# A change to a kernel

A Trainium2 kernel in Tile for eight cores. Each change is traced through the code before it is run; then its result is given, and at the end why.

## The reference

~~~python
import numpy as np
import jax
import jax.numpy as jnp
def _softmax(x, axis=-1):
    return jax.nn.softmax(x, axis=axis)
def _gelu(x):
    return jax.nn.gelu(x, approximate=True)
def _silu(x):
    return jax.nn.silu(x)
def _sigmoid(x):
    return jax.nn.sigmoid(x)
def _layernorm(x, axis=-1, eps=1e-05):
    m = jnp.mean(x, axis=axis, keepdims=True)
    v = jnp.var(x, axis=axis, keepdims=True)
    return (x - m) / jnp.sqrt(v + eps)
def _scatter_add(tgt, idx, src, axis=0):
    return tgt.at[idx].add(src)
def _segment_sum(src, seg, n):
    return jax.ops.segment_sum(src, seg, n)
kernel_name = 'mk_prb_d1_jaxref_r4_0bb327'
def setup_float32(seed: int=0):
    np.random.seed(seed)
    _w = jnp.asarray
    def _L0_attn_setup():
        import jax, jax.numpy as jnp
        import numpy as np
        H = 16
        SEG = 512
        DIL = 8
        BLOCK_M = 64
        key = jax.random.key(0)
        k1, k2, k3 = jax.random.split(key, 3)
        B, M, D = (2, 2048, 256)
        x = jax.random.normal(k1, (B, M, D), dtype=jnp.float32)
        Wqkv = jax.random.normal(k2, (3 * D, D), dtype=jnp.float32) * 0.02
        Wout = jax.random.normal(k3, (D, D), dtype=jnp.float32) * 0.02
        return {'x': x, 'Wqkv': Wqkv, 'Wout': Wout}
    _L0_attn_in = _L0_attn_setup()
    def _L0_ffn_setup():
        import jax, jax.numpy as jnp
        import numpy as np
        HIDDEN = 256
        INTER = 1024
        key = jax.random.key(0)
        k1, k2, k3, k4, k5 = jax.random.split(key, 5)
        hidden_states = jax.random.normal(k1, (4, 512, HIDDEN), dtype=jnp.float32)
        W1 = jax.random.normal(k2, (HIDDEN, INTER), dtype=jnp.float32) * (1.0 / np.sqrt(HIDDEN))
        b1 = jax.random.normal(k3, (INTER,), dtype=jnp.float32) * 0.02
        W2 = jax.random.normal(k4, (INTER, HIDDEN), dtype=jnp.float32) * (1.0 / np.sqrt(INTER))
        b2 = jax.random.normal(k5, (HIDDEN,), dtype=jnp.float32) * 0.02
        return {'hidden_states': hidden_states, 'W1': W1, 'b1': b1, 'W2': W2, 'b2': b2}
    _L0_ffn_in = _L0_ffn_setup()
    _d = {'L0_attn_x': _L0_attn_in['x'], 'L0_attn_Wqkv': _L0_attn_in['Wqkv'], 'L0_attn_Wout': _L0_attn_in['Wout'], 'L0_ffn_W1': _L0_ffn_in['W1'], 'L0_ffn_b1': _L0_ffn_in['b1'], 'L0_ffn_W2': _L0_ffn_in['W2'], 'L0_ffn_b2': _L0_ffn_in['b2']}
    _x0 = _d['L0_attn_x']
    _d['L0_attn_x'] = jax.random.normal(jax.random.fold_in(jax.random.key(0), 1), (16, 1024, 256), dtype=_x0.dtype)
    del _x0
    return _d
def reference_float32(L0_attn_x, L0_attn_Wqkv, L0_attn_Wout, L0_ffn_W1, L0_ffn_b1, L0_ffn_W2, L0_ffn_b2):
    def _L0_attn_ref(x, Wqkv, Wout):
        import jax, jax.numpy as jnp
        import numpy as np
        H = 16
        SEG = 512
        DIL = 8
        BLOCK_M = 64
        B, M, D = x.shape
        hd = D // H
        scale = hd ** (-0.5)
        S = M // SEG
        Kn = SEG // DIL
        nb = SEG // BLOCK_M
        qkv = jnp.einsum('bmd,ed->bme', x, Wqkv).reshape(B, M, 3, H, hd)
        qkv = jnp.transpose(qkv, (2, 0, 3, 1, 4))
        q, k, v = (qkv[0] * scale, qkv[1], qkv[2])
        q4 = q.reshape(B, H, S, SEG, hd)
        k4 = k.reshape(B, H, S, SEG, hd)[:, :, :, ::DIL]
        v4 = v.reshape(B, H, S, SEG, hd)[:, :, :, ::DIL]
        scores = jnp.einsum('bhspd,bhskd->bhspk', q4, k4)
        scores = scores.reshape(B, H, S, nb, BLOCK_M, Kn)
        c = jnp.max(scores, axis=4, keepdims=True)
        w = jnp.exp(scores - c)
        den = jnp.sum(w, axis=-1) + 1e-10
        num = jnp.einsum('bhsnmk,bhskd->bhsnmd', w, v4)
        out = num / den[..., None]
        out = out.reshape(B, H, M, hd)
        out = jnp.transpose(out, (0, 2, 1, 3)).reshape(B, M, D)
        return jnp.einsum('bmd,ed->bme', out, Wout)
    def _L0_ffn_ref(hidden_states, W1, b1, W2, b2):
        import jax, jax.numpy as jnp
        import numpy as np
        HIDDEN = 256
        INTER = 1024
        h = jax.nn.relu(jnp.einsum('bsh,hi->bsi', hidden_states, W1) + b1)
        return jnp.einsum('bsi,ih->bsh', h, W2) + b2
    x = L0_attn_x
    xn = _layernorm(x, axis=-1)
    x = x + _L0_attn_ref(xn, L0_attn_Wqkv, L0_attn_Wout) + _L0_ffn_ref(xn, L0_ffn_W1, L0_ffn_b1, L0_ffn_W2, L0_ffn_b2)
    return x
_drawn_inputs = setup_float32
def setup_float32(seed=0):
    import zlib
    import numpy as np
    out = dict(_drawn_inputs(seed))
    spreads = {}
    factors = {'L0_attn_Wqkv': 5.357, 'L0_attn_Wout': 5.332, 'L0_ffn_b1': 4.93, 'L0_ffn_b2': 3.541}
    for name, (base, spread) in spreads.items():
        noise = np.random.default_rng([zlib.crc32(name.encode()), seed]).standard_normal(out[name].shape)
        drawn = base * np.exp(spread * noise) if base else spread * noise
        out[name] = jnp.asarray(drawn.astype(out[name].dtype))
    for name, factor in factors.items():
        out[name] = (out[name] * factor).astype(out[name].dtype)
    return out
def setup_inputs():
    return {k: jnp.asarray(v).astype(jnp.bfloat16) for k, v in setup_float32(0).items()}
def reference(**inputs):
    out = reference_float32(**{k: v.astype(jnp.float32) for k, v in inputs.items()})
    return jax.tree.map(lambda v: v.astype(jnp.bfloat16), out)
~~~

## The kernel

This version passes the check below.

~~~python
import numpy as np
import ml_dtypes
import concourse.bass as bass
import concourse.tile as tile
from concourse import mybir
from concourse.libnrt import ArmIdentity, get_dma_mask_from_physical
BF = mybir.dt.bfloat16
F32 = mybir.dt.float32
ACT = mybir.ActivationFunctionType
ALU = mybir.AluOpType
AX = mybir.AxisListType
NSEG = 4
NJ = 4
D = 256
INTER = 1024
PA = {ArmIdentity(k, n=128).logical: ArmIdentity(k, n=128).pa for k in range(128)}
ORDER = """
vbd:G warm:A bn_0_0:D bn_0_2:D rs_0_0:A xn_0_0:G wqt_1:P xn_0_1:D rs_0_2:A wqt_0:P xn_0_2:D
wqe_1:A xn_0_3:D bn_1_0:D xt_0:P wqe_0:A b1t:P xte_0:A bn_2_0:D b1e:A rs_1_0:A kk_0:P qq_0_0:P
kke_0:A xn_1_3:G f1_0_0:P qqe_0_0:A f1_0_3:P f1e_0_0:A xn_1_0:D f1_0_2:P xn_1_2:D xn_1_1:G
bn_3_0:D rs_2_0:A f1_0_7:P f1e_0_3:A sc_0_0_1:P f1e_0_2:A xn_2_3:G sc_0_0_0:P xt_1:P f1e_0_7:A
mx_0_0_0:D qq_0_1:P xte_1:A rd_2_1:G f1_0_5:P xn_2_0:G f1_0_6:P xn_2_1:D f1e_0_5:A mx_0_0_1:D
qq_1_1:P qqe_0_1:A f1_1_2:P xn_2_2:G f1e_0_6:A sb_0_0_0:D f1_1_7:P qqe_1_1:A f1_1_6:P f1e_1_2:A
rs_3_0:G sb_0_0_1:D xt_2:P f1e_1_6:A sc_0_1_1:P xte_2:A rd_1_0:G vv_1:P mx_0_1_1:D sc_0_1_0:P
rd_0_2:G vve_1:A kk_1:P f1_2_0:P f1e_1_7:A xn_3_1:G mx_0_1_0:D f1_1_1:P kke_1:A f1e_2_0:A kk_2:P
qq_1_0:P f1e_1_1:A sb_0_1_1:D rd_0_0:G f1_2_2:P qqe_1_0:A rd_2_0:G f1_2_1:P f1e_2_2:A sb_0_1_0:D
kb_1:G f1_0_1:P f1e_2_1:A qq_2_1:P xn_3_3:G ex_0_0_1:A f1e_0_1:D sc_1_0_0:P sc_1_0_1:P qqe_2_1:D
qq_2_0:P xn_3_2:G kke_2:A ex_0_0_0:A f1_1_0:P mx_1_0_1:D f1_0_4:P qqe_2_0:A rd_3_2:G f1_1_3:P
mx_1_0_0:D f1e_1_0:A xn_3_0:G f1_1_4:P f1e_0_4:A f1_2_5:P sb_1_0_1:D f1e_1_3:A kb_2:G f1_1_5:P
f1e_2_5:A xt_3:P rd_2_3:G sb_1_0_0:D f1e_1_5:A sc_1_1_0:P rd_1_3:G xte_3:A vv_0:P rd_1_2:G
vv_2:P mx_1_1_0:D sc_1_1_1:P vve_0:A rd_0_3:G ad_0_0:P vve_2:A an_0_0:P f1e_1_4:A rd_3_3:G
mx_1_1_1:D qq_3_0:P ln_0_0:A rd_3_0:G f1_3_5:P re_0_0:A sb_1_1_0:D rd_0_1:G f2_0_0:P ex_0_1_0:A
rd_1_1:G sb_1_1_1:D f2_0_1:P rd_3_1:G qqe_3_0:A ex_0_1_1:A rd_2_2:G kk_3:P nm_0_0:D sc_2_1_0:P
kke_3:A sc_2_1_1:P f1e_3_5:A mx_2_1_0:D ad_0_1:P kb_3:G an_0_1:P ln_0_1:A f2_0_2:P mx_2_1_1:D
re_0_1:A ex_1_1_1:A wot:P f2_0_3:P nm_0_1:D woe:A sb_2_1_1:D ex_1_1_0:A qq_3_1:P op_0_3:P
op_0_2:P sb_2_1_0:D qqe_3_1:A op_0_0:P op_0_1:P ex_1_0_0:A vv_3:P fi_0_1:D ad_1_1:P vve_3:A
sc_2_0_0:P fi_0_0:D ex_1_0_1:A sc_2_0_1:P f1_3_4:P mx_2_0_1:D f2_1_2:P ln_1_1:A f1e_3_4:A
mx_2_0_0:D f1_2_7:P ex_2_1_1:A f1_2_3:P sb_2_0_1:D f2_1_3:P f1e_2_3:A f1e_2_7:A sb_2_0_0:D
ad_1_0:P re_1_1:A an_1_1:P an_1_0:P ln_1_0:A sc_3_1_0:P nm_1_1:D re_1_0:A sc_3_1_1:P f1_2_6:P
mx_3_1_0:D ex_2_1_0:A f2_1_0:P ex_2_0_0:A nm_1_0:D f2_1_1:P mx_3_1_1:D f1e_2_6:A op_1_2:P
ex_2_0_1:A f1_3_3:P sb_3_1_0:D op_1_1:P op_1_3:P f1e_3_3:A f1_2_4:P fi_1_1:D op_1_0:P f1e_2_4:A
sb_3_1_1:D ad_2_1:P ad_2_0:P ln_2_1:A an_2_0:P sc_3_0_0:P ln_2_0:A fi_1_0:D sc_3_0_1:P an_2_1:P
re_2_0:A mx_3_0_1:D f2_2_0:P re_2_1:A ex_3_1_0:A nm_2_1:D f1_3_2:P f2_2_1:P nm_2_0:D ex_3_1_1:A
mx_3_0_0:D op_2_0:P f1e_3_2:A op_2_1:P f1_3_0:P fi_2_0:D f2_2_2:P f1e_3_0:A sb_3_0_1:D op_2_2:P
f2_2_3:P sb_3_0_0:D ex_3_0_1:A f1_3_6:P ex_3_0_0:A op_2_3:P f1_3_7:P fi_2_1:D f1e_3_6:A ad_3_0:P
f1e_3_7:D ad_3_1:P ln_3_0:A f1_3_1:P re_3_0:A an_3_1:P f1e_3_1:D ln_3_1:A an_3_0:P nm_3_0:D
re_3_1:A f2_3_2:P nm_3_1:D op_3_2:P f2_3_0:P fi_3_2:D op_3_0:P f2_3_1:P fi_3_0:D op_3_1:P
f2_3_3:P fi_3_1:D op_3_3:P fi_3_3:D
"""
PE_SUB = []
WARM = 8
def input_shard_spec():
    return {"L0_attn_x": (("core_a", "core_b", "hbm"), None, None)}
def kernel(tc, ins, outs):
    nc = tc.nc
    x, Wqkv, Wout = ins["L0_attn_x"], ins["L0_attn_Wqkv"], ins["L0_attn_Wout"]
    W1, b1, W2, b2 = ins["L0_ffn_W1"], ins["L0_ffn_b1"], ins["L0_ffn_W2"], ins["L0_ffn_b2"]
    out = outs[0]
    xv = x.rearrange("b t d -> (b t) d").rearrange("(s j p) d -> s p j d", s=NSEG, j=NJ, p=128)
    ov = out.rearrange("b t d -> (b t) d").rearrange(
        "(r s j p) d -> s j p r d", r=8, s=NSEG, j=NJ, p=128)
    ident_d = nc.inline_tensor(np.eye(128, dtype=ml_dtypes.bfloat16), name="ident_c")
    p = np.arange(128)
    mask_np = np.stack([((p // 16) % 2 == 0), ((p // 16) % 2 == 1)], axis=1).astype(np.float32)
    mask_d = nc.inline_tensor(mask_np, name="mask_c")
    with (
        tc.sbuf_pool(name="const", bufs=1) as cp,
        tc.sbuf_pool(name="persist", bufs=1) as pp,
        tc.sbuf_pool(name="work", bufs=2) as wp,
        tc.psum_pool(name="ps_sc", bufs=2) as ps_sc,
        tc.psum_pool(name="ps_p", bufs=4) as ps_p,
    ):
        xs = [pp.tile([128, NJ, D], BF, name=f"x{s}") for s in range(NSEG)]
        ident = cp.tile([128, 128], BF, name="ident")
        mask = cp.tile([128, 2], F32, name="mask")
        wqkv_raw = cp.tile([128, 6, D], BF, name="wqkv_raw")
        wout_raw = cp.tile([128, 2, D], BF, name="wout_raw")
        w1 = cp.tile([128, 2, INTER], BF, name="w1")
        w2 = cp.tile([128, 8, D], BF, name="w2")
        b1r = cp.tile([8, 128], BF, name="b1r")
        b2b = cp.tile([128, D], BF, name="b2b")
        wqkv_v = Wqkv.rearrange("(c p) d -> p c d", p=128)
        nc.sync.dma_start(out=xs[0][:, 0:2], in_=xv[0][:, 0:2])
        nc.scalar.dma_start(out=xs[0][:, 2:4], in_=xv[0][:, 2:4])
        nc.sync.dma_start(out=wqkv_raw[:], in_=wqkv_v)
        nc.scalar.dma_start(out=ident[:], in_=ident_d[:, :])
        nc.sync.dma_start(out=xs[1][:], in_=xv[1])
        nc.sync.dma_start(out=b1r[:], in_=b1.rearrange("(c p) -> c p", p=128))
        nc.sync.dma_start(out=mask[:], in_=mask_d[:, :])
        nc.sync.dma_start(out=w1[:], in_=W1.rearrange("(c p) i -> p c i", p=128))
        nc.sync.dma_start(out=xs[2][:], in_=xv[2])
        nc.sync.dma_start(out=xs[3][:], in_=xv[3])
        nc.sync.dma_start(out=wout_raw[:], in_=Wout.rearrange("(c p) d -> p c d", p=128))
        nc.sync.dma_start(out=w2[:], in_=W2.rearrange("(c p) d -> p c d", p=128))
        nc.sync.dma_start(out=b2b[:], in_=b2[:].partition_broadcast(128))
        vbd = pp.tile([128, NSEG, 8, 32], BF, name="vbd")
        wqkvT = cp.tile([128, 2, 3 * D], BF, name="wqkvT")
        woutT = cp.tile([128, 2, D], BF, name="woutT")
        b1T = cp.tile([128, 8], F32, name="b1T")
        rx = pp.tile([128, NSEG, 7, NJ, D], BF, name="rx")
        def per_seg(pool, shape, dt, name):
            return [pool.tile(shape, dt, name=f"{name}{s}") for s in range(NSEG)]
        sts = per_seg(pp, [128, NJ, 6], F32, "st")
        mvs = per_seg(pp, [128, NJ, 2], F32, "mv")
        lnvs = per_seg(pp, [128, NJ], F32, "lnv")
        rstds = per_seg(pp, [128, NJ], F32, "rstd")
        xns = per_seg(pp, [128, NJ, D], BF, "xn")
        xnTs = per_seg(pp, [128, 2, 512], BF, "xnT")
        qTs = per_seg(pp, [128, 2, 512], BF, "qT")
        kbds = per_seg(pp, [128, 2, 2, 64], BF, "kbd")
        xbs = per_seg(pp, [128, NJ, D], F32, "xb")
        hTs = per_seg(pp, [128, 8, 512], BF, "hT")
        atTs = qTs
        ofs = xns
        live = {}
        czs = [pp.tile([128, 4, 32], BF, name=f"cz{k}") for k in range(2)] if PE_SUB else []
        wz = xns[NSEG - 1][:].rearrange("p a b -> p (a b)")[:, 0:512]
        mhalf = cp.tile([128, NJ], F32, name="mhalf")
        eps_ln = cp.tile([128, 1], F32, name="eps_ln")
        eps_den = cp.tile([128, 1], F32, name="eps_den")
        onesbd = cp.tile([128, 32], BF, name="onesbd")
        ws = per_seg(pp, [128, 8, 512], BF, "w")
        sds = [pp.tile([128, 1024], BF, name=f"sd{k}") for k in range(4 if PE_SUB else 5)]
        sds.append(wqkv_raw[:].rearrange("p a b -> p (a b)")[:, 0:1024])
        n_sd = iter(range(1000))
        def wtile(s):
            return ws[s]
        E = mybir.EngineType
        by_letter = {"P": nc.tensor, "A": nc.scalar, "D": nc.vector, "G": nc.gpsimd}
        def bank(shape, dt):
            return ps_p.tile(shape, dt, name="p", tag="p")
        def copy(eng, dst, src):
            (nc.scalar.copy if eng is nc.scalar else nc.vector.tensor_copy)(dst, src)
        def xk(s, dc):
            return xnTs[s][:, dc].rearrange("p (k e) -> p k e", e=8)[:, :, 0]
        def u_warm(eng):
            nc.scalar.preload_act_table_set("natural_log_exp_and_others")
        def u_vbd(eng):
            nc.gpsimd.memset(vbd[:], 0.0)
            nc.gpsimd.memset(onesbd[:], 0.0)
            nc.gpsimd.memset(onesbd[0:64, 0:16], 1.0)
            nc.gpsimd.memset(onesbd[64:128, 16:32], 1.0)
            if PE_SUB:
                for cz in czs:
                    nc.gpsimd.memset(cz[:], 0.0)
        def u_wqt(eng, dc):
            pt = live["wq", dc] = bank([128, 768], BF)
            for ec in range(6):
                nc.tensor.transpose(pt[:, ec * 128:(ec + 1) * 128],
                                    wqkv_raw[:, ec, dc * 128:(dc + 1) * 128], ident[:])
        def u_wqe(eng, dc):
            copy(eng, wqkvT[:, dc, :], live["wq", dc][:])
        def u_b1t(eng):
            live["b1"] = bank([128, 8], BF)
            nc.tensor.transpose(live["b1"][:], b1r[:], ident[0:8, 0:8])
        def u_b1e(eng):
            copy(eng, b1T[:], live["b1"][:])
        def u_wot(eng):
            pt = live["wo"] = bank([128, 2, D], BF)
            for dc in range(2):
                for ec in range(2):
                    nc.tensor.transpose(pt[:, dc, ec * 128:(ec + 1) * 128],
                                        wout_raw[:, ec, dc * 128:(dc + 1) * 128], ident[:])
        def u_woe(eng):
            copy(eng, woutT[:], live["wo"][:])
        def u_bn(eng, s, a):
            b = a + 2 if s == 0 else NJ
            for j in range(a, b):
                nc.vector.bn_stats(sts[s][:, j, :], xs[s][:, j, :])
            for j in range(a, b):
                nc.vector.bn_aggr(mvs[s][:, j, :], sts[s][:, j, :])
        def u_rs(eng, s, a):
            b = a + 2 if s == 0 else NJ
            if eng is nc.scalar:
                nc.scalar.activation(lnvs[s][:, a:b], mvs[s][:, a:b, 1], ACT.Ln, bias=eps_ln[:])
                nc.scalar.activation(rstds[s][:, a:b], lnvs[s][:, a:b], ACT.Exp, scale=-0.5)
            else:
                nc.gpsimd.tensor_scalar(lnvs[s][:, a:b], mvs[s][:, a:b, 1], 1e-5, None, ALU.add)
                nc.gpsimd.tensor_tensor(rstds[s][:, a:b], lnvs[s][:, a:b], mhalf[:, a:b], ALU.pow)
        def u_xn(eng, s, j):
            eng.tensor_scalar(xns[s][:, j, :], xs[s][:, j, :], mvs[s][:, j, 0:1],
                              rstds[s][:, j:j + 1], ALU.subtract, ALU.mult)
        def u_rd(eng, s, j):
            nc.gpsimd.tensor_tensor(xbs[s][:, j, :], xs[s][:, j, :], b2b[:], ALU.add)
        def u_xt(eng, s):
            pt = live["xt", s] = bank([128, 2, 512], BF)
            for j in range(NJ):
                for dc in range(2):
                    nc.tensor.transpose(pt[:, dc, j * 128:(j + 1) * 128],
                                        xns[s][:, j, dc * 128:(dc + 1) * 128], ident[:])
        def u_xte(eng, s):
            copy(eng, xnTs[s][:], live["xt", s][:])
        def u_kk(eng, s):
            pk = live["kk", s] = bank([128, 2, 64], F32)
            for c in range(2):
                for dc in range(2):
                    nc.tensor.matmul(pk[:, c, :], wqkvT[:, dc, D + c * 128:D + (c + 1) * 128],
                                     xk(s, dc), start=(dc == 0), stop=(dc == 1))
        def u_kke(eng, s):
            pk = live["kk", s]
            if s > 0:
                kr = live["kr", s] = wp.tile([128, 2, 64], BF, name="kr")
                copy(eng, kr[:], pk[:])
                return
            for h2 in range(2):
                if eng is nc.scalar:
                    eng.activation(kbds[s][:, :, h2, :], pk[:], ACT.Copy, scale=mask[:, h2:h2 + 1])
                else:
                    eng.tensor_scalar(kbds[s][:, :, h2, :], pk[:], mask[:, h2:h2 + 1], None, ALU.mult)
        def u_kb(eng, s):
            nc.gpsimd.tensor_tensor(kbds[s][:], live["kr", s][:].unsqueeze(2).broadcast_to([128, 2, 2, 64]),
                                    mask[:].unsqueeze(1).unsqueeze(3).broadcast_to([128, 2, 2, 64]), ALU.mult)
        def u_qq(eng, s, c):
            pq = live["qq", s, c] = bank([128, 512], F32)
            for dc in range(2):
                nc.tensor.matmul(pq[:], wqkvT[:, dc, c * 128:(c + 1) * 128], xnTs[s][:, dc, :],
                                 start=(dc == 0), stop=(dc == 1))
        def u_qqe(eng, s, c):
            copy(eng, qTs[s][:, c, :], live["qq", s, c][:])
        def u_vv(eng, s):
            pv = live["vv", s] = bank([128, 8, 32], F32)
            for dc in range(2):
                for h2 in range(2):
                    nc.tensor.matmul(pv[64 * h2:64 * h2 + 64].rearrange("p a b -> p (a b)"), xk(s, dc),
                                     wqkvT[:, dc, 2 * D:3 * D], start=(dc == 0), stop=(dc == 1))
        def u_vve(eng, s):
            pv = live["vv", s]
            copy(eng, vbd[0:64, s, :, 0:16], pv[0:64, :, 0:16])
            copy(eng, vbd[64:128, s, :, 16:32], pv[64:128, :, 16:32])
        def blocks(sc):
            return sc[:].rearrange("p h (n m) -> p (h n) m", m=64)
        def u_sc(eng, s, c, h):
            sc = live["sc", s, c, h] = ps_sc.tile([128, 2, 512], F32, name="sc")
            for k in range(2):
                rows = slice(64 * h + 32 * k, 64 * h + 32 * k + 32)
                nc.tensor.matmul(sc[:, k, :], kbds[s][rows, c].rearrange("p a b -> p (a b)"),
                                 qTs[s][rows, c, :], start=True, stop=(s, c, h) not in PE_SUB)
        def u_mx(eng, s, c, h):
            if (s, c, h) in PE_SUB:
                cm = live["mx", s, c, h] = czs[PE_SUB.index((s, c, h)) % 2]
                dst = cm[:, 2 * h:2 * h + 2, 0:8]
                src = live["sc", s, c, h][:].rearrange("p h (n m) -> p h n m", m=64)
            else:
                cm = live["mx", s, c, h] = wp.tile([128, 16], F32, name="cm", bufs=4)
                dst, src = cm[:], blocks(live["sc", s, c, h])
            nc.vector.tensor_reduce(dst, src, AX.X, ALU.max)
        def u_ct(eng, s, c, h):
            pt = live["ct", s, c, h] = bank([128, 128], BF)
            nc.tensor.transpose(pt[:], live["mx", s, c, h][:].rearrange("p a b -> p (a b)"), ident[:])
        def u_cte(eng, s, c, h):
            cT = live["cT", s, c, h] = wp.tile([128, 128], BF, name="cT", bufs=2)
            rows = slice(64 * h, 64 * h + 64)
            copy(eng, cT[rows, :], live["ct", s, c, h][rows, :])
        def u_cs(eng, s, c, h):
            for k in range(2):
                rows = slice(64 * h + 32 * k, 64 * h + 32 * k + 32)
                nc.tensor.matmul(live["sc", s, c, h][:, k, :], live["cT", s, c, h][rows, :], ind[rows, :],
                                 start=False, stop=True)
        def u_sb(eng, s, c, h):
            sd = live["sb", s, c, h] = sds[next(n_sd) % len(sds)]
            nc.vector.tensor_tensor(sd[:, 0:1024].rearrange("p (n m) -> p n m", m=64), blocks(live["sc", s, c, h]),
                                    live["mx", s, c, h][:].unsqueeze(2).broadcast_to([128, 16, 64]),
                                    ALU.subtract)
        def u_ex(eng, s, c, h):
            g = c * 4 + 2 * h
            src = (live["sc", s, c, h][:].rearrange("p k m -> p (k m)") if (s, c, h) in PE_SUB
                   else live["sb", s, c, h][:, 0:1024])
            nc.scalar.activation(wtile(s)[:, g:g + 2, :].rearrange("p a b -> p (a b)"), src, ACT.Exp, scale=0.25)
        def u_an(eng, s, c):
            pn = live["an", s, c] = bank([128, 512], F32)
            for k in range(4):
                nc.tensor.matmul(pn[32 * k:32 * k + 32, :], vbd[:, s, 4 * c + k, :], wtile(s)[:, 4 * c + k, :],
                                 start=True, stop=True)
        def u_ad(eng, s, c):
            pd = live["ad", s, c] = bank([128, 512], F32)
            for k in range(4):
                nc.tensor.matmul(pd[32 * k:32 * k + 32, :], onesbd[:], wtile(s)[:, 4 * c + k, :],
                                 start=True, stop=True)
        def u_ln(eng, s, c):
            rec = live["re", s, c] = wp.tile([128, 512], F32, name="rec", bufs=3)
            nc.scalar.activation(rec[:], live["ad", s, c][:], ACT.Ln, bias=eps_den[:])
        def u_re(eng, s, c):
            rec = live["re", s, c]
            nc.scalar.activation(rec[:], rec[:], ACT.Exp, scale=-1.0)
        def u_nm(eng, s, c):
            nc.vector.tensor_tensor(atTs[s][:, c, :], live["an", s, c][:], live["re", s, c][:], ALU.mult)
        def u_f1(eng, s, i):
            ph = live["f1", s, i] = bank([128, 512], F32)
            for dc in range(2):
                nc.tensor.matmul(ph[:], w1[:, dc, i * 128:(i + 1) * 128], xnTs[s][:, dc, :],
                                 start=(dc == 0), stop=(dc == 1))
        def u_f1e(eng, s, i):
            ph = live["f1", s, i]
            if eng is nc.scalar:
                eng.activation(hTs[s][:, i, :], ph[:], ACT.Relu, bias=b1T[:, i:i + 1])
            else:
                eng.tensor_scalar(hTs[s][:, i, :], ph[:], b1T[:, i:i + 1], 0.0, ALU.add, ALU.max)
        def po(s, j):
            if s == NSEG - 1:
                return live["po", s, j // 2][:, j % 2, 0:D]
            return live["po", s, j // 2][:, j % 2, :]
        def u_f2(eng, s, j):
            if j % 2 == 0:
                live["po", s, j // 2] = (ps_sc.tile([128, 2, 512], F32, name="sc") if s == NSEG - 1
                                         else bank([128, 2, D], F32))
            for i in range(8):
                nc.tensor.matmul(po(s, j), hTs[s][:, i, j * 128:(j + 1) * 128], w2[:, i, :],
                                 start=(i == 0 and (s == NSEG - 1 or j % 2 == 0)), stop=False)
        def u_op(eng, s, j):
            last = s == NSEG - 1 or live.setdefault(("op", s, j // 2), j) != j
            for dc in range(2):
                nc.tensor.matmul(po(s, j), atTs[s][:, dc, j * 128:(j + 1) * 128], woutT[:, dc, :],
                                 start=False, stop=(dc == 1 and last))
        def u_fi(eng, s, j):
            if s == NSEG - 1:
                nc.vector.tensor_tensor(ofs[s][:, j, :], po(s, j), xbs[s][:, j, :], ALU.add)
            else:
                js = slice(j * 2, j * 2 + 2)
                nc.vector.tensor_tensor(ofs[s][:, js, :], live["po", s, j][:], xbs[s][:, js, :], ALU.add)
        units = {k[2:]: f for k, f in list(locals().items()) if k.startswith("u_")}
        done = []
        with tc.manual_schedule(engines={E.PE, E.Activation, E.DVE, E.Pool}):
            nc.vector.memset(wz, 0.0)
            nc.gpsimd.memset(mhalf[:], -0.5)
            nc.gpsimd.memset(eps_ln[:], 1e-5)
            nc.gpsimd.memset(eps_den[:], 1e-10)
            pz = ps_sc.tile([128, 2, 512], F32, name="sc")
            def keep_warm(n):
                for k in range(n):
                    nc.tensor.matmul(pz[:, k % 2, :], wz[:, 0:128], wz, start=True, stop=True)
            keep_warm(WARM)
            for unit in ORDER.split():
                name, letter = unit.split(":")
                kind, *idx = name.split("_")
                units[kind](by_letter[letter], *map(int, idx))
                if name == "xt_0":
                    keep_warm(3)
                if kind == "fi":
                    done.append(tuple(map(int, idx)))
        pieces = [(s, j, j + 1) if s == NSEG - 1 else (s, 2 * j, 2 * j + 2) for s, j in done]
        with tc.collective(replica_groups=[list(range(8))], shared_outs=[rx[:]], sems=len(pieces)) as cc:
            for arm in tc.SwitchCoreId([mybir.EngineType.Pool, mybir.EngineType.SP], n=128):
                r = arm.logical % 8
                base = arm.logical - r
                me = PA[arm.logical]
                if r == 0:
                    total = 0
                    for q in range(1, 8):
                        total += bin(get_dma_mask_from_physical(PA[base + q].phys, me.phys)).count("1")
                    cc.wait_entry_barrier(synchronizes=[rx[:]])
                    for k, (s, a, b) in enumerate(pieces):
                        for j in range(a, b):
                            nc.sync.dma_start(out=ov[s, j][:, 0], in_=ofs[s][:, j])
                        cc.wait_inc(cc.sems[k], total, acquire=[rx[:, s, :, a:b]])
                        for j in range(a, b):
                            nc.sync.dma_start(out=ov[s, j][:, 1:8], in_=rx[:, s, :, j])
                else:
                    dst = PA[base]
                    for k, (s, a, b) in enumerate(pieces):
                        cc.remote_dma(rx[:, s, r - 1, a:b], ofs[s][:, a:b], remote_sem=cc.sems[k],
                                      pid=dst.pnc, routing_id=dst.rid,
                                      dma_engine_mask=get_dma_mask_from_physical(me.phys, dst.phys))
~~~

## The check

Each version is built for the chip and then run in the instruction-level simulator with its race detector on. The run must end, and the outputs must be finite and agree with the reference within bounds. A version can fail by a data race, a semaphore race, a deadlock, NaN or inf, wrong values, a read of memory that it has not written, or a refusal by the build. The simulator fills memory that was never written with NaN and refuses most reads of bytes that still belong to an earlier tile. Tile gives a tile its slot at its first write; tiles of one tag take their slots in the order in which the code first writes them, while other ready work may be reordered; a deadlock over slots is found when the kernel is built. The race detector takes semaphore waits and drains, with what follows from them, as order. Queue order serves between TensorE's matmuls and transposes, except in the row-tile case below; on another engine it does not order a compute instruction's write after an earlier compute instruction's read, whatever the distance. It also counts as data races, when nothing orders them, two engines on one PSUM bank and 32-partition quadrant, reads included; two matmuls from different row tiles of one tiling mode into one bank and quadrant; and two Pool instructions in which different Q7 cores both read or both write the same 16 partitions, the cores being counted from each operand's start partition. A wait on an engine's compute instruction covers its earlier compute instructions. Most reads of SBUF or PSUM bytes last written under another tensor's name are refused, padding included.

## Change 1, to the kernel above

~~~diff
--- before.py
+++ after.py
@@ -15,40 +15,44 @@
 INTER = 1024
 PA = {ArmIdentity(k, n=128).logical: ArmIdentity(k, n=128).pa for k in range(128)}
 ORDER = """
-vbd:G warm:A bn_0_0:D bn_0_2:D rs_0_0:A xn_0_0:G wqt_1:P xn_0_1:D rs_0_2:A wqt_0:P xn_0_2:D
-wqe_1:A xn_0_3:D bn_1_0:D xt_0:P wqe_0:A b1t:P xte_0:A bn_2_0:D b1e:A rs_1_0:A kk_0:P qq_0_0:P
-kke_0:A xn_1_3:G f1_0_0:P qqe_0_0:A f1_0_3:P f1e_0_0:A xn_1_0:D f1_0_2:P xn_1_2:D xn_1_1:G
-bn_3_0:D rs_2_0:A f1_0_7:P f1e_0_3:A sc_0_0_1:P f1e_0_2:A xn_2_3:G sc_0_0_0:P xt_1:P f1e_0_7:A
-mx_0_0_0:D qq_0_1:P xte_1:A rd_2_1:G f1_0_5:P xn_2_0:G f1_0_6:P xn_2_1:D f1e_0_5:A mx_0_0_1:D
-qq_1_1:P qqe_0_1:A f1_1_2:P xn_2_2:G f1e_0_6:A sb_0_0_0:D f1_1_7:P qqe_1_1:A f1_1_6:P f1e_1_2:A
-rs_3_0:G sb_0_0_1:D xt_2:P f1e_1_6:A sc_0_1_1:P xte_2:A rd_1_0:G vv_1:P mx_0_1_1:D sc_0_1_0:P
-rd_0_2:G vve_1:A kk_1:P f1_2_0:P f1e_1_7:A xn_3_1:G mx_0_1_0:D f1_1_1:P kke_1:A f1e_2_0:A kk_2:P
-qq_1_0:P f1e_1_1:A sb_0_1_1:D rd_0_0:G f1_2_2:P qqe_1_0:A rd_2_0:G f1_2_1:P f1e_2_2:A sb_0_1_0:D
-kb_1:G f1_0_1:P f1e_2_1:A qq_2_1:P xn_3_3:G ex_0_0_1:A f1e_0_1:D sc_1_0_0:P sc_1_0_1:P qqe_2_1:D
-qq_2_0:P xn_3_2:G kke_2:A ex_0_0_0:A f1_1_0:P mx_1_0_1:D f1_0_4:P qqe_2_0:A rd_3_2:G f1_1_3:P
-mx_1_0_0:D f1e_1_0:A xn_3_0:G f1_1_4:P f1e_0_4:A f1_2_5:P sb_1_0_1:D f1e_1_3:A kb_2:G f1_1_5:P
-f1e_2_5:A xt_3:P rd_2_3:G sb_1_0_0:D f1e_1_5:A sc_1_1_0:P rd_1_3:G xte_3:A vv_0:P rd_1_2:G
-vv_2:P mx_1_1_0:D sc_1_1_1:P vve_0:A rd_0_3:G ad_0_0:P vve_2:A an_0_0:P f1e_1_4:A rd_3_3:G
-mx_1_1_1:D qq_3_0:P ln_0_0:A rd_3_0:G f1_3_5:P re_0_0:A sb_1_1_0:D rd_0_1:G f2_0_0:P ex_0_1_0:A
-rd_1_1:G sb_1_1_1:D f2_0_1:P rd_3_1:G qqe_3_0:A ex_0_1_1:A rd_2_2:G kk_3:P nm_0_0:D sc_2_1_0:P
-kke_3:A sc_2_1_1:P f1e_3_5:A mx_2_1_0:D ad_0_1:P kb_3:G an_0_1:P ln_0_1:A f2_0_2:P mx_2_1_1:D
-re_0_1:A ex_1_1_1:A wot:P f2_0_3:P nm_0_1:D woe:A sb_2_1_1:D ex_1_1_0:A qq_3_1:P op_0_3:P
-op_0_2:P sb_2_1_0:D qqe_3_1:A op_0_0:P op_0_1:P ex_1_0_0:A vv_3:P fi_0_1:D ad_1_1:P vve_3:A
-sc_2_0_0:P fi_0_0:D ex_1_0_1:A sc_2_0_1:P f1_3_4:P mx_2_0_1:D f2_1_2:P ln_1_1:A f1e_3_4:A
-mx_2_0_0:D f1_2_7:P ex_2_1_1:A f1_2_3:P sb_2_0_1:D f2_1_3:P f1e_2_3:A f1e_2_7:A sb_2_0_0:D
-ad_1_0:P re_1_1:A an_1_1:P an_1_0:P ln_1_0:A sc_3_1_0:P nm_1_1:D re_1_0:A sc_3_1_1:P f1_2_6:P
-mx_3_1_0:D ex_2_1_0:A f2_1_0:P ex_2_0_0:A nm_1_0:D f2_1_1:P mx_3_1_1:D f1e_2_6:A op_1_2:P
-ex_2_0_1:A f1_3_3:P sb_3_1_0:D op_1_1:P op_1_3:P f1e_3_3:A f1_2_4:P fi_1_1:D op_1_0:P f1e_2_4:A
-sb_3_1_1:D ad_2_1:P ad_2_0:P ln_2_1:A an_2_0:P sc_3_0_0:P ln_2_0:A fi_1_0:D sc_3_0_1:P an_2_1:P
-re_2_0:A mx_3_0_1:D f2_2_0:P re_2_1:A ex_3_1_0:A nm_2_1:D f1_3_2:P f2_2_1:P nm_2_0:D ex_3_1_1:A
-mx_3_0_0:D op_2_0:P f1e_3_2:A op_2_1:P f1_3_0:P fi_2_0:D f2_2_2:P f1e_3_0:A sb_3_0_1:D op_2_2:P
-f2_2_3:P sb_3_0_0:D ex_3_0_1:A f1_3_6:P ex_3_0_0:A op_2_3:P f1_3_7:P fi_2_1:D f1e_3_6:A ad_3_0:P
-f1e_3_7:D ad_3_1:P ln_3_0:A f1_3_1:P re_3_0:A an_3_1:P f1e_3_1:D ln_3_1:A an_3_0:P nm_3_0:D
-re_3_1:A f2_3_2:P nm_3_1:D op_3_2:P f2_3_0:P fi_3_2:D op_3_0:P f2_3_1:P fi_3_0:D op_3_1:P
-f2_3_3:P fi_3_1:D op_3_3:P fi_3_3:D
+vbd:G warm:A bn_0_0:D bn_0_2:D rs_0_0:A xn_0_0:G wqt_1:P xn_0_1:D rs_0_2:A wqt_0:P xn_0_3:D
+wqe_1:A xn_0_2:D bn_1_0:D xt_0:P wqe_0:A b1t:P xte_0:A b1e:D bn_2_0:D rs_1_0:A kk_0:P f1_0_7:P
+kke_0:A xn_1_1:G qq_0_1:P f1e_0_7:A qq_0_0:P xn_1_3:D qqe_0_1:A vv_0:P rs_2_0:G xn_1_2:D
+xn_1_0:D qqe_0_0:A f1_0_3:P bn_3_0:D vve_0:A xt_1:P f1e_0_3:A xn_2_2:G sc_0_1_1:P xte_1:A
+sc_0_0_0:P f1_0_0:P mx_0_0_0:D f1_0_4:P rd_2_1:G f1e_0_0:A f1_0_1:P xn_2_0:G f1e_0_4:A
+mx_0_1_1:D qq_1_0:P f1e_0_1:A f1_1_7:P xn_2_3:G qqe_1_0:A sb_0_0_0:D f1_0_2:P f1e_1_7:A kk_1:P
+f1_0_5:P f1e_0_2:A xn_2_1:G kke_1:D qq_1_1:P sb_0_1_1:D f1e_0_5:A sc_0_0_1:P qqe_1_1:A rd_2_0:G
+vv_1:P mx_0_0_1:D ex_0_0_0:A sc_0_1_0:P rd_3_0:G xt_2:P rs_3_0:G vve_1:A mx_0_1_0:D f1_0_6:P
+xte_2:A f1_1_4:P f1_1_0:P sb_0_0_1:D kb_1:G f1e_0_6:A f1_1_3:P xn_3_2:G f1e_1_4:A f1_1_5:P
+sb_0_1_0:D f1e_1_0:A qq_2_0:P f1e_1_5:A xn_3_1:G sc_1_1_0:P f1e_1_3:D ex_0_0_1:A sc_1_1_1:P
+wot:P mx_1_1_1:D f1_2_7:P xn_3_0:G qqe_2_0:A f1_1_6:P woe:A qq_2_1:P mx_1_1_0:D xn_3_3:G
+f1e_2_7:A f1_1_1:P f1e_1_6:A f1_2_1:P sb_1_1_1:D f1e_1_1:A rd_1_2:G xt_3:P qqe_2_1:A rd_1_3:G
+ad_0_0:P sb_1_1_0:D xte_3:A sc_1_0_1:P rd_0_3:G f1_1_2:P rd_3_2:G f1e_2_1:A mx_1_0_1:D
+sc_1_0_0:P rd_2_3:G f1e_1_2:A f1_2_0:P ln_0_0:A rd_3_3:G mx_1_0_0:D f2_0_0_0:P f1e_2_0:A
+rd_0_0:G kk_2:P qq_3_0:P kke_2:A sb_1_0_1:D rd_0_1:G ex_0_1_0:A f1_2_3:P qq_3_1:P kb_2:G
+f1e_2_3:A f2_0_1_0:P sb_1_0_0:D rd_0_2:G ex_0_1_1:A f2_0_1_1:P rd_1_0:G qqe_3_0:D sc_2_1_0:P
+rd_2_2:G qqe_3_1:A sc_2_0_1:P ad_0_1:P mx_2_1_0:D re_0_0:A an_0_1:P rd_1_1:G an_0_0:P ln_0_1:A
+rd_3_1:G f2_0_0_1:P nm_0_0:D ex_1_1_0:A f2_0_2_0:P mx_2_0_1:D f1_2_4:P re_0_1:A f2_0_3_0:P
+f1e_2_4:A nm_0_1:D f2_0_2_1:P ex_1_1_1:A sb_2_1_0:D f1_3_5:P op_0_2:P ex_1_0_0:A kk_3:P op_0_0:P
+sb_2_0_1:D op_0_1:P f2_0_3_1:P kke_3:A f1e_3_5:A op_0_3:P kb_3:G fi_0_0:D vv_2:P ex_1_0_1:A
+vv_3:P fi_0_1:D sc_2_0_0:P sc_2_1_1:P vve_3:A ad_1_1:P mx_2_0_0:D vve_2:A ad_1_0:P ln_1_1:A
+an_1_0:P an_1_1:P re_1_1:A mx_2_1_1:D f2_1_0_0:P ln_1_0:A f2_1_1_0:P re_1_0:A nm_1_1:D
+f2_1_0_1:P ex_2_0_1:A f1_3_2:P sb_2_0_0:D f2_1_1_1:P f1e_3_2:A f2_1_2_0:P sb_2_1_1:D ex_2_1_0:A
+f2_1_2_1:P sc_3_1_0:P ex_2_0_0:A nm_1_0:D sc_3_1_1:P f1_2_2:P mx_3_1_1:D f2_1_3_0:P f1e_2_2:A
+f1_2_6:P ex_2_1_1:A sb_3_1_1:D op_1_1:P f1_2_5:P f1e_2_6:A op_1_0:P op_1_2:P mx_3_1_0:D
+f1e_2_5:A op_1_3:P f1_3_1:P ex_3_1_1:A f2_1_3_1:P fi_1_0:D f2_2_2_0:P f1e_3_1:A sb_3_1_0:D
+ad_2_1:P ad_2_0:P ln_2_1:A fi_1_1:D sc_3_0_0:P sc_3_0_1:P ln_2_0:A an_2_1:P mx_3_0_0:D an_2_0:P
+re_2_0:A f2_2_0_0:P re_2_1:A nm_2_0:D f2_2_0_1:P ex_3_1_0:A f2_2_1_0:P nm_2_1:D f2_2_1_1:P
+sb_3_0_0:D op_2_0:P op_2_1:P ad_3_1:P fi_2_0:D f2_2_3_0:P ln_3_1:A mx_3_0_1:D op_2_2:P re_3_1:A
+f2_2_2_1:P ex_3_0_0:A f1_3_3:P sb_3_0_1:D f2_2_3_1:P f1e_3_3:A op_2_3:P f1_3_4:P fi_2_1:D
+ex_3_0_1:A f1_3_0:P f1e_3_4:D an_3_1:P f1e_3_0:A ad_3_0:P nm_3_1:D f1_3_6:P ln_3_0:A f1_3_7:P
+re_3_0:A f1e_3_6:D an_3_0:P f1e_3_7:A f2_3_2_0:P nm_3_0:D f2_3_2_1:P op_3_2:P f2_3_3_0:P
+fi_3_2:D op_3_3:P f2_3_3_1:P f2_3_0_0:P fi_3_3:D f2_3_0_1:P op_3_0:P f2_3_1_0:P fi_3_0:D
+f2_3_1_1:P op_3_1:P fi_3_1:D
 """
 PE_SUB = []
 WARM = 8
+PO_POOLS = "ss"
 def input_shard_spec():
     return {"L0_attn_x": (("core_a", "core_b", "hbm"), None, None)}
 def kernel(tc, ins, outs):
@@ -122,7 +126,7 @@
         ws = per_seg(pp, [128, 8, 512], BF, "w")
         sds = [pp.tile([128, 1024], BF, name=f"sd{k}") for k in range(4 if PE_SUB else 5)]
         sds.append(wqkv_raw[:].rearrange("p a b -> p (a b)")[:, 0:1024])
-        n_sd = iter(range(1000))
+        free_sd = list(range(len(sds)))
         def wtile(s):
             return ws[s]
         E = mybir.EngineType
@@ -257,7 +261,8 @@
                 nc.tensor.matmul(live["sc", s, c, h][:, k, :], live["cT", s, c, h][rows, :], ind[rows, :],
                                  start=False, stop=True)
         def u_sb(eng, s, c, h):
-            sd = live["sb", s, c, h] = sds[next(n_sd) % len(sds)]
+            live["sd", s, c, h] = free_sd.pop(0)
+            sd = live["sb", s, c, h] = sds[live["sd", s, c, h]]
             nc.vector.tensor_tensor(sd[:, 0:1024].rearrange("p (n m) -> p n m", m=64), blocks(live["sc", s, c, h]),
                                     live["mx", s, c, h][:].unsqueeze(2).broadcast_to([128, 16, 64]),
                                     ALU.subtract)
@@ -266,6 +271,8 @@
             src = (live["sc", s, c, h][:].rearrange("p k m -> p (k m)") if (s, c, h) in PE_SUB
                    else live["sb", s, c, h][:, 0:1024])
             nc.scalar.activation(wtile(s)[:, g:g + 2, :].rearrange("p a b -> p (a b)"), src, ACT.Exp, scale=0.25)
+            if (s, c, h) not in PE_SUB:
+                free_sd.append(live["sd", s, c, h])
         def u_an(eng, s, c):
             pn = live["an", s, c] = bank([128, 512], F32)
             for k in range(4):
@@ -295,22 +302,29 @@
                 eng.activation(hTs[s][:, i, :], ph[:], ACT.Relu, bias=b1T[:, i:i + 1])
             else:
                 eng.tensor_scalar(hTs[s][:, i, :], ph[:], b1T[:, i:i + 1], 0.0, ALU.add, ALU.max)
+        def in_sc(s, j):
+            return s == NSEG - 1 and PO_POOLS[j // 2] == "s"
         def po(s, j):
-            if s == NSEG - 1:
-                return live["po", s, j // 2][:, j % 2, 0:D]
-            return live["po", s, j // 2][:, j % 2, :]
-        def u_f2(eng, s, j):
-            if j % 2 == 0:
-                live["po", s, j // 2] = (ps_sc.tile([128, 2, 512], F32, name="sc") if s == NSEG - 1
+            t = live["po", s, j // 2]
+            return t[:, j % 2, 0:D]
+        def group(s, j, n_mm):
+            key = ("grp", s, j if in_sc(s, j) else j // 2)
+            left = live.get(key, 3 if in_sc(s, j) else 6)
+            first = left == (3 if in_sc(s, j) else 6)
+            live[key] = left - 1
+            return [(first and k == 0, left == 1 and k == n_mm - 1) for k in range(n_mm)]
+        def u_f2(eng, s, j, half):
+            if half == 0 and j % 2 == 0:
+                live["po", s, j // 2] = (ps_sc.tile([128, 2, 512], F32, name="sc") if in_sc(s, j)
                                          else bank([128, 2, D], F32))
-            for i in range(8):
+            for k, (start, stop) in enumerate(group(s, j, 4)):
+                i = 4 * half + k
                 nc.tensor.matmul(po(s, j), hTs[s][:, i, j * 128:(j + 1) * 128], w2[:, i, :],
-                                 start=(i == 0 and (s == NSEG - 1 or j % 2 == 0)), stop=False)
+                                 start=start, stop=stop)
         def u_op(eng, s, j):
-            last = s == NSEG - 1 or live.setdefault(("op", s, j // 2), j) != j
-            for dc in range(2):
+            for dc, (start, stop) in enumerate(group(s, j, 2)):
                 nc.tensor.matmul(po(s, j), atTs[s][:, dc, j * 128:(j + 1) * 128], woutT[:, dc, :],
-                                 start=False, stop=(dc == 1 and last))
+                                 start=start, stop=stop)
         def u_fi(eng, s, j):
             if s == NSEG - 1:
                 nc.vector.tensor_tensor(ofs[s][:, j, :], po(s, j), xbs[s][:, j, :], ALU.add)
~~~

### Trace

1. The diff, in order.
 - ORDER is rewritten. f2 units now carry a half index (`f2_s_j_half`), and many engines and positions change (`b1e:D`, `kke_1:D`, `rs_2:G`, `wot` earlier).
 - `PO_POOLS = "ss"` is added.
 - `n_sd` becomes the list `free_sd`, with six indices. `u_sb` pops one, and `u_ex` appends it back.
 - `in_sc`, `po`, `group`, `u_f2` and `u_op` are rewritten. They touch PSUM tags "sc" (2 slots of 2 banks) and "p" (4 slots of 1 bank), and the start/stop flags.

2. Unit parsing. `rs_2_0:G` gives s=2, a=0. Pool reads `mhalf`, which is memset on Pool before ORDER, and `mvs[2]`, written by `bn_2_0:D` earlier. For `rs_3_0:G`, `bn_3_0:D` also precedes it. `b1e:D` is a DVE copy from a bf16 PSUM bank into F32 `b1T`, and reads may have any dtype. `kke_1:D` has s>0, so `kr` is written by `tensor_copy`. All are legal.

3. `free_sd`: can it run empty? The sb and ex order is as follows.
 - sb000 takes 0, sb011 takes 1, ex000 frees 0, sb001 takes 2, sb010 takes 3, and ex001 frees 2. The list is 4,5,0,2.
 - sb111 takes 4, sb110 takes 5, sb101 takes 0, ex010 frees 3, sb100 takes 2, and ex011 frees 1. The list is 3,1.
 - ex110 frees 5, ex111 frees 4, sb210 takes 3, ex100 frees 2, sb201 takes 1, and ex101 frees 0. The list is 5,4,2,0.
 - sb200 takes 5, with ex201 ahead of it freeing 1. sb211 takes 4, ex210 frees 3, ex200 frees 5, ex211 frees 4, and sb311 takes 2.
 The list never empties, and each reuse is of an index whose ex was already written, so Tile orders the write after that read by its WAR tracking. Index 5 aliases `wqkv_raw`, whose last reads are `wqt_0` and `wqt_1`. Both precede the first use of 5, and the slice carries the tile's own name.

4. Tag "sc" has two slots, and first writes go in code order. pz comes first; the extra `keep_warm(3)` after `xt_0` uses pz again. Next are sc_0_0_1's counterparts in the new order: sc011 takes the other slot, then sc000 takes pz's slot after its last matmul. sc001 needs sc000 released, and sb000 is printed before sc001. sc010 needs sc011 released, and sb011 is earlier. sc110 needs the slot of sc001, and `sb_0_0_1` is earlier. sc111 needs sc010, and `sb_0_1_0` precedes it. sc101 needs sc110 (sb110) or sc111 (sb111), and both precede. sc100 needs the other, which is free. sc210 comes after sb101 and sb100. sc201 directly follows it, and both segment-1 slots are free. sc200 and sc211 follow sb210 and sb201. sc310 and sc311 follow sb200 and sb211. sc300 and sc301 follow sb311 and sb310.

5. The segment 3 `po` tiles. `f2_3_2_0` has half 0 and j=2, so it allocates po(3,1) after sb300 and sb301, both printed earlier. `f2_3_0_0` allocates po(3,0) in the other slot. `f2_3_3_0` uses po(3,1), already allocated by j=2. No cycle appears on this tag.

6. Tag "p" has four slots. Does any allocation come before the evacuation of the tile four back is scheduled on an engine that waits on PE? The early run is wqt1, wqt0, xt0, b1t, kk0, f1_0_7, qq01, qq00, vv0, f1_0_3. kk0 needs one release (wqe_1), and f1_0_7 needs wqe_0. qq01 needs xte_0 and qq00 needs b1e. vv0 needs kke_0, and f1_0_3 needs f1e_0_7. The only PE work that these evacuations depend on is earlier.

7. The "p" tag where po tiles are long lived.
 - `f2_0_0_0` allocates po00, and live around it are ad00 (ln_0_0 printed before it) and f1_2_0. After it come kk2, qq30, f1_2_3, qq31, and then `f2_0_1_0` in the same tile.
 - Then come ad01 (after qqe_3_0 and qqe_3_1), an01, and an00. With po00, ad01, an01 and an00 all four slots are held. `f2_0_0_1` adds no tile.
 - `f2_0_2_0` allocates po01 after ln_0_1 frees ad01. f1_2_4 needs nm_0_0, which needs an00 and re_0_0, printed earlier. Held are po00, po01, an01 and f1_2_4.
 - f1_3_5 follows nm_0_1, and kk3 follows f1e_2_4. This is at most four. vv2 needs f1_3_5, kk3 or po00 released, and all three evacuations (f1e_3_5, kke_3, fi_0_0) are printed before it. vv3 fits after another of them.

8. The same count later. After fi_0_1: vv2, vv3, ad11, ad10; then an10 after vve_3 and an11 after vve_2. po10 needs ln_1_1, which is printed. `f2_1_1_0` adds none. f1_3_2 needs ln_1_0, printed, with po10, an10, an11 held. po11 at `f2_1_2_0` needs nm_1_1 and takes that slot. f1_2_2 follows f1e_3_2 and nm_1_0. f1_2_6 makes four with po10, po11 and f1_2_2. f1_2_5 needs f1e_2_2, and f1_3_1 needs f1e_2_6. `f2_2_2_0` allocates po21 after fi_1_0; held are po11, f1_3_1 and po21. ad21 fits, ad20 follows f1e_3_1, an21 follows ln_2_1 and fi_1_1, and an20 follows ln_2_0. po20 at `f2_2_0_0` follows: po21, an21 and an20 are held and ad20 is released. ad31 follows nm_2_0 and nm_2_1.

9. Is po21 allocated with j=2? `half == 0 and j % 2 == 0` is met at `f2_2_2_0` before `f2_2_3_0`. `op_2_0` and `op_2_1` follow the j=0 tile. For segment 0, `op_0_2` follows `f2_0_2_1`.

10. `group` flags. For bank sharing, key (s, j//2) starts at 6, and first is true only on the first unit's k=0. Segment 0, po00: f2_0_0_0 starts, and later `f2_0_1_0` writes columns 256:512 with bits cleared, so it overwrites, as the Trainium skill's PSUM page states for later groups. The count is four halves plus two ops, which is 6, so stop lands on the last. In segment 3 each j has its own bank (`t[:, j % 2, 0:D]`), with 3 units: f2, f2, op. The order `f2_3_3_0, op_3_3, f2_3_3_1` ends stop on the half. Then `fi_3_3` is printed after it. For fi_0_0, the last unit of po00 is `op_0_1`, printed before it. For fi_1_0, op_1_1, op_1_0 and all halves (f2_1_0_1, f2_1_1_1) precede. For fi_1_1, `f2_1_3_1` precedes. For fi_2_1, op_2_3 precedes.

11. Bank conflict in segment 3: `fi_3_2` reads bank 0 of po(3,1) while `op_3_3` writes bank 1. Banks differ. `fi_3_0` and `f2_3_1_0` likewise.

12. Data producers. `f2_0_0_0` reads hT[0] chunks 0–3, all evacuated (f1e_0_0 to f1e_0_3). Half 1 needs 4–7: f1e_0_4, 0_5, 0_6, 0_7 precede. Segment 1 first half: f1e_1_0..3 precede. Segment 2 half 0 at `f2_2_2_0`: f1e_2_0, 2_1, 2_2, 2_3 precede; half 1 needs f1e_2_4..7, all precede. Segment 3: f1e_3_0, 3_1, 3_2, 3_3 precede, and half 1 needs 3_4, 3_5, 3_6, 3_7, with f1e_3_7 before `f2_3_2_1`. f1_1_2 and f1e_1_2 precede `f2_1_0_0`.

13. Aliases. `atTs = qTs`: nm_0_0 writes qT[0][:,0] after sc000 and sc001; nm_3_1 and nm_3_0 come after all sc_3. `ofs = xns`: fi_s follows xt_s. `xns[3]` holds `wz`, whose last reader is `keep_warm(3)` after `xt_0`; xn_3_2 is later. `an_0_1` reads vbd[:,0], written by vve_0. `op` needs woe, which precedes. xbs[0] rows rd_0_0..3 precede fi_0_0; rd_1_0..3, rd_2_0..3 and rd_3_0..3 all appear.

14. `pieces` follows `done`: the fi order is 0_0, 0_1, 1_0, 1_1, 2_0, 2_1, 3_2, 3_3, 3_0, 3_1, which is ten pieces as before, and sems is `len(pieces)`. Each piece's sem has its own index on both sides.

15. Weighing. The riskiest new accesses are the free-list `sd` buffers and the interleaved groups in one po bank. The first is closed by `free_sd.append` following ex, and the second by `first` being true once per bank. The forecast is a pass, with slot order on tag "p" the leftover risk.

Verdict before the run: it passes the check (chance of passing: 87 in 100).

### Result

The version passed the check.

## Why change 1 passed

A near version gave wrong values:

~~~text
AssertionError: relative error 2.363697e-01 > 2e-2
assert 0.2363696914167971 < 0.02
~~~

From that version to this one:

~~~diff
--- before.py
+++ after.py
@@ -127,5 +127,5 @@
         sds = [pp.tile([128, 1024], BF, name=f"sd{k}") for k in range(4 if PE_SUB else 5)]
         sds.append(wqkv_raw[:].rearrange("p a b -> p (a b)")[:, 0:1024])
-        n_sd = iter(range(1000))
+        free_sd = list(range(len(sds)))
         def wtile(s):
             return ws[s]
@@ -262,5 +262,6 @@
                                  start=False, stop=True)
         def u_sb(eng, s, c, h):
-            sd = live["sb", s, c, h] = sds[next(n_sd) % len(sds)]
+            live["sd", s, c, h] = free_sd.pop(0)
+            sd = live["sb", s, c, h] = sds[live["sd", s, c, h]]
             nc.vector.tensor_tensor(sd[:, 0:1024].rearrange("p (n m) -> p n m", m=64), blocks(live["sc", s, c, h]),
                                     live["mx", s, c, h][:].unsqueeze(2).broadcast_to([128, 16, 64]),
@@ -271,4 +272,6 @@
                    else live["sb", s, c, h][:, 0:1024])
             nc.scalar.activation(wtile(s)[:, g:g + 2, :].rearrange("p a b -> p (a b)"), src, ACT.Exp, scale=0.25)
+            if (s, c, h) not in PE_SUB:
+                free_sd.append(live["sd", s, c, h])
         def u_an(eng, s, c):
             pn = live["an", s, c] = bank([128, 512], F32)
~~~

The riskiest place is the reuse of the `sds` buffers, because the new ORDER does not run the exps in the order of the subtractions. `ex_0_1_1` comes after `sb_1_0_0`, six subtractions after `sb_0_1_1`.

In the near version, `sds[next(n_sd) % len(sds)]` rotates through six entries, so the second subtraction, `sb_0_1_1`, takes entry 1. The eighth, `sb_1_0_0`, takes entry 1 again while `ex_0_1_1` is still unwritten. Tile keeps conflicting accesses to a buffer in the order the code writes them, so `ex_0_1_1` reads segment 1's differences. The result is ordered and finite but wrong. This is the only collision in the sixteen subtractions, and it fits the relative error of 2.363697e-01. The message names no pair; the pair follows from a recount of the printed ORDER, and the lines that differ remove exactly this reuse.

Here `free_sd.append(live["sd", s, c, h])` returns an index only once its `ex` has been written. At `sb_1_0_0` the list is 2, 3, so it takes 2 and leaves 1 with `sb_0_1_1`. The list is never empty at a `pop(0)`: it holds at least two indices before each pop and at least one after.

The rule comes from the code: a hand-picked buffer must not be rewritten, in program order, before its last reader. The old ORDER kept the rotation safe, since each `ex` preceded the reuse of its entry.

On a chip. No chip run of this version is shown, and a pass in the simulator leaves that open.

The trace in hindsight. Step 3 decided it: its list, recounted, matches at each of the thirteen pops it gives, the last three also find free indices, and `sb_1_0_0` takes index 2 while `sb_0_1_1` still holds 1. It did not show which pair the old rotation would break, which the recount gives and the near version's run bears out. Step 8 stops at `ad_3_1`, so the tail of tag "p" was left uncounted; the build and the pass settle that, as well as the interleaved groups of step 10. No step rested on left-out lines.

To carry over. When a reordered schedule meets buffers picked by a rotating counter, check for each reuse that the previous contents' last reader is written earlier in program order; dependency tracking keeps the written order and cannot restore overwritten values.
